# Filler matmuls around the second absolute-maximum spread in the feed-forward tail, between the last gate/up chunk and the down projection

A Trainium2 kernel in raw Bass, reviewed for correctness before it was run.

## The reference

~~~python
import numpy as np
import jax
import jax.numpy as jnp
def _softmax(x, axis=-1):
    return jax.nn.softmax(x, axis=axis)
def _gelu(x):
    return jax.nn.gelu(x, approximate=True)
def _silu(x):
    return jax.nn.silu(x)
def _sigmoid(x):
    return jax.nn.sigmoid(x)
def _layernorm(x, axis=-1, eps=1e-05):
    m = jnp.mean(x, axis=axis, keepdims=True)
    v = jnp.var(x, axis=axis, keepdims=True)
    return (x - m) / jnp.sqrt(v + eps)
def _scatter_add(tgt, idx, src, axis=0):
    return tgt.at[idx].add(src)
def _segment_sum(src, seg, n):
    return jax.ops.segment_sum(src, seg, n)
kernel_name = 'mk_flamingo_gated_d1_seqx_r4_4389c5'
def setup_inputs(seed: int=0):
    np.random.seed(seed)
    _w = jnp.asarray
    def _rec_inputs():
        import jax
        import jax.numpy as jnp
        _rk = jax.random.key(seed)
        x = 7.22e-05 + 1 * jax.random.normal(jax.random.fold_in(_rk, 1), (8, 256, 256), jnp.float32)
        _lenS = 256 - jax.random.randint(jax.random.fold_in(_rk, 7), (8,), 0, max(1, 256 // 4) + 1, jnp.int32)
        _lenS2 = 256 - jax.random.randint(jax.random.fold_in(_rk, 8), (8,), 0, max(1, 256 // 4) + 1, jnp.int32)
        _ctx_1024P = jax.random.normal(jax.random.fold_in(_rk, 11), (8, 16, 256), jnp.float32)
        _ctx_1024c = jax.random.dirichlet(jax.random.fold_in(_rk, 511), 0.3 * jnp.ones((16,), jnp.float32), (8, 256))
        _ctx_1024t = jnp.einsum('bsk,bkd->bsd', _ctx_1024c, _ctx_1024P)
        _ctx_1024t = _ctx_1024t * jax.lax.rsqrt(jnp.mean(jnp.square(_ctx_1024t)) + 1e-12) * 0.953939
        ctx_1024 = 4.13588e-05 + 0.999923 * (_ctx_1024t + 0.3 * jax.random.normal(jax.random.fold_in(_rk, 611), (8, 256, 256), jnp.float32))
        _validS = jnp.arange(256)[None, :] < _lenS[:, None]
        _validS2 = jnp.arange(256)[None, :] < _lenS2[:, None]
        _causal = jnp.tril(jnp.ones((256, 256), dtype=bool))
        mask_BxS2_bf1 = jnp.ones((8, 256), dtype=bool)
        mask_BxSxS2_bf1 = jnp.ones((8, 256, 256), dtype=bool)
        _g = jax.random.normal(jax.random.fold_in(_rk, 9001), (2, 1), jnp.float32)
        _g = jnp.sign(_g) * jnp.maximum(jnp.abs(_g), 1.0) + (_g == 0) * 1.0
        g_xattn = _g[0]
        g_ffn = _g[1]
        return (x, ctx_1024, mask_BxS2_bf1, mask_BxSxS2_bf1, g_xattn, g_ffn)
    x, ctx_1024, mask_BxS2_bf1, mask_BxSxS2_bf1, g_xattn, g_ffn = _rec_inputs()
    def _L0_xattn_setup():
        import jax, jax.numpy as jnp
        import numpy as np
        N, L, E, H = (4, 512, 256, 16)
        D = E // H
        key = jax.random.key(seed)
        ks = jax.random.split(key, 8)
        s = 1.0 / np.sqrt(E)
        return {'Q': jax.random.normal(ks[0], (N, L, E), jnp.float32), 'K': jax.random.normal(ks[1], (N, L, E), jnp.float32), 'V': jax.random.normal(ks[2], (N, L, E), jnp.float32), 'Wq': jax.random.normal(ks[3], (E, E), jnp.float32) * s, 'Wk': jax.random.normal(ks[4], (E, E), jnp.float32) * s, 'Wv': jax.random.normal(ks[5], (E, E), jnp.float32) * s, 'Wo': jax.random.normal(ks[6], (E, E), jnp.float32) * s, 'bo': jax.random.normal(ks[7], (E,), jnp.float32) * s, 'padding_mask': jnp.ones((N, L), dtype=bool), 'attention_mask': jnp.ones((N, L, L), dtype=bool)}
    _L0_xattn_all = _L0_xattn_setup()
    _L0_xattn_in = {k: v for k, v in _L0_xattn_all.items() if k in ('Wq', 'Wk', 'Wv', 'Wo', 'bo')}
    del _L0_xattn_all
    def _L0_ffn_setup():
        import jax, jax.numpy as jnp
        import numpy as np
        QMAX = 127.0
        def _ste_round(v):
            return v + jax.lax.stop_gradient(jnp.round(v) - v)
        def _act_fake_quant(x, clip_factor):
            scale = jax.nn.sigmoid(clip_factor) * jnp.max(jnp.abs(x)) / QMAX
            return jnp.clip(_ste_round(x / scale), -QMAX - 1.0, QMAX) * scale
        def _weight_fake_quant(w):
            scale = jnp.max(jnp.abs(w), axis=1, keepdims=True) / QMAX
            return jnp.clip(_ste_round(w / scale), -QMAX - 1.0, QMAX) * scale
        key = jax.random.key(seed)
        k1, k2, k3, k4 = jax.random.split(key, 4)
        B, S, H, I = (8, 2048, 256, 704)
        return {'x': jax.random.normal(k1, (B, S, H), dtype=jnp.float32), 'clip_x': jnp.full((1,), 4.0, dtype=jnp.float32), 'clip_down': jnp.full((1,), 4.0, dtype=jnp.float32), 'w_gate': jax.random.normal(k2, (I, H), dtype=jnp.float32) * 0.02, 'w_up': jax.random.normal(k3, (I, H), dtype=jnp.float32) * 0.02, 'w_down': jax.random.normal(k4, (H, I), dtype=jnp.float32) * 0.02}
    _L0_ffn_all = _L0_ffn_setup()
    _L0_ffn_in = {k: v for k, v in _L0_ffn_all.items() if k in ('clip_x', 'clip_down', 'w_gate', 'w_up', 'w_down')}
    del _L0_ffn_all
    return {'x': x, 'ctx_1024': ctx_1024, 'mask_BxS2_bf1': mask_BxS2_bf1, 'mask_BxSxS2_bf1': mask_BxSxS2_bf1, 'g_xattn': g_xattn, 'g_ffn': g_ffn, 'L0_xattn_Wq': _L0_xattn_in['Wq'], 'L0_xattn_Wk': _L0_xattn_in['Wk'], 'L0_xattn_Wv': _L0_xattn_in['Wv'], 'L0_xattn_Wo': _L0_xattn_in['Wo'], 'L0_xattn_bo': _L0_xattn_in['bo'], 'L0_ffn_clip_x': _L0_ffn_in['clip_x'], 'L0_ffn_clip_down': _L0_ffn_in['clip_down'], 'L0_ffn_w_gate': _L0_ffn_in['w_gate'], 'L0_ffn_w_up': _L0_ffn_in['w_up'], 'L0_ffn_w_down': _L0_ffn_in['w_down']}
def reference(x, ctx_1024, mask_BxS2_bf1, mask_BxSxS2_bf1, g_xattn, g_ffn, L0_xattn_Wq, L0_xattn_Wk, L0_xattn_Wv, L0_xattn_Wo, L0_xattn_bo, L0_ffn_clip_x, L0_ffn_clip_down, L0_ffn_w_gate, L0_ffn_w_up, L0_ffn_w_down):
    import jax
    import jax.numpy as jnp
    def _L0_xattn_ref(Q, K, V, Wq, Wk, Wv, Wo, bo, padding_mask, attention_mask):
        import jax, jax.numpy as jnp
        import numpy as np
        N, L, E, H = (4, 512, 256, 16)
        D = E // H
        n, lq, e = Q.shape
        q = jnp.einsum('nle,fe->nlf', Q, Wq).reshape(n, lq, H, D).transpose(0, 2, 1, 3)
        k = jnp.einsum('nle,fe->nlf', K, Wk).reshape(n, -1, H, D).transpose(0, 2, 1, 3)
        v = jnp.einsum('nle,fe->nlf', V, Wv).reshape(n, -1, H, D).transpose(0, 2, 1, 3)
        attn = jnp.einsum('nhqd,nhkd->nhqk', q, k) / jnp.sqrt(jnp.asarray(D, q.dtype))
        neg_inf = jnp.asarray(-jnp.inf, attn.dtype)
        attn = jnp.where(padding_mask[:, None, :, None], attn, neg_inf)
        attn = jnp.where(attention_mask[:, None], attn, neg_inf)
        p = jax.nn.softmax(attn, axis=-1)
        out = jnp.einsum('nhqk,nhkd->nhqd', p, v)
        out = out.transpose(0, 2, 1, 3).reshape(n, lq, e)
        return jnp.einsum('nle,fe->nlf', out, Wo) + bo
    def _L0_ffn_ref(x, clip_x, clip_down, w_gate, w_up, w_down):
        import jax, jax.numpy as jnp
        import numpy as np
        QMAX = 127.0
        def _ste_round(v):
            return v + jax.lax.stop_gradient(jnp.round(v) - v)
        def _act_fake_quant(x, clip_factor):
            scale = jax.nn.sigmoid(clip_factor) * jnp.max(jnp.abs(x)) / QMAX
            return jnp.clip(_ste_round(x / scale), -QMAX - 1.0, QMAX) * scale
        def _weight_fake_quant(w):
            scale = jnp.max(jnp.abs(w), axis=1, keepdims=True) / QMAX
            return jnp.clip(_ste_round(w / scale), -QMAX - 1.0, QMAX) * scale
        xq = _act_fake_quant(x, clip_x[0])
        gate = jnp.einsum('bsh,ih->bsi', xq, _weight_fake_quant(w_gate))
        up = jnp.einsum('bsh,ih->bsi', xq, _weight_fake_quant(w_up))
        h = _act_fake_quant(jax.nn.silu(gate) * up, clip_down[0])
        return jnp.einsum('bsi,hi->bsh', h, _weight_fake_quant(w_down))
    x = x + jnp.tanh(g_xattn[0]) * _L0_xattn_ref(_layernorm(x, axis=-1), ctx_1024, ctx_1024, L0_xattn_Wq, L0_xattn_Wk, L0_xattn_Wv, L0_xattn_Wo, L0_xattn_bo, mask_BxS2_bf1, mask_BxSxS2_bf1)
    x = x + jnp.tanh(g_ffn[0]) * _L0_ffn_ref(_layernorm(x, axis=-1), L0_ffn_clip_x, L0_ffn_clip_down, L0_ffn_w_gate, L0_ffn_w_up, L0_ffn_w_down)
    return x
_drawn_inputs = setup_inputs
def setup_inputs(seed=0):
    import zlib
    import numpy as np
    out = dict(_drawn_inputs(seed))
    spreads = {}
    factors = {}
    for name, (base, spread) in spreads.items():
        noise = np.random.default_rng([zlib.crc32(name.encode()), seed]).standard_normal(out[name].shape)
        drawn = base * np.exp(spread * noise) if base else spread * noise
        out[name] = jnp.asarray(drawn.astype(out[name].dtype))
    for name, factor in factors.items():
        out[name] = (out[name] * factor).astype(out[name].dtype)
    return out
~~~

## The kernel before

This version passed the check below.

Parts that the change does not touch are left out, as marked.

~~~python
from contextlib import ExitStack
import concourse.bass as bass
from concourse import mybir
P = 128
ALU = mybir.AluOpType
ACT = mybir.ActivationFunctionType
AX = mybir.AxisListType
F32 = mybir.dt.float32
BF16 = mybir.dt.bfloat16
U8 = mybir.dt.uint8
I8 = mybir.dt.int8
MAGIC = 12582912.0
QMAX = 127.0
MASKED = 1e30
EPS = 1e-5
class Chain:
    def __init__(self, engine, sem):
        self.engine, self.sem, self.base, self.n = engine, sem, 0, 0
    def then(self, instruction):
        instruction.then_inc(self.sem, 1)
        self.n += 1
        return self.base + self.n
# ... lines 23 to 34 left out
def flamingo_block(nc, x, ctx_in, mask_rows, mask_full, g_xattn, g_ffn, Wq, Wk, Wv, Wo, bo,
                   clip_x, clip_down, w_gate, w_up, w_down, out):
    B, S, E = x.shape
    I = w_gate.shape[0]
    H = 16
    D = E // H
    EC = E // P
    QC = S // P
    NT = B * QC
    T = B * S
    IC = -(-I // P)
    ILAST = I - (IC - 1) * P
    GROUPS = H // 4
    TERM_GROUPS = ((0, 3, 0), (3, 2, 1), (5, 1, 2))
    HI, MID, LO = (0, 2), (1, 1), (2, 0)
    KR = 6 * D
    KM = KR + 2
    HH = H // 2
    NB = S // 32
    NCH = 4
    CW = T // NCH
    CT = CW // P
    ONTO = 5
    AHEAD = 2
    PE_AT = {"max_tr": 1, ("pv", 1): H + 1, ("out", 1): 2 * H + 3, "next_max_tr": 9, ("pv", 0): 9,
             ("out", 0): H + 11}
    DVE_AT = {("row_max", 0): 3 * H + 12, ("turn", 1): H + 4, ("rec", 1): H + 5, ("back", 1): H + 9,
              ("stats", 0): 2 * H + 12, ("stats", 1): 2 * H + 12, ("turn", 0): 12,
              ("rec", 0): 13, ("means", 0): 2 * H + 13, ("back", 0): H + 3}
    ACT_AT = {"max": 1, ("scaled", 1): 2 * H + 3, "next_max": 9, ("scaled", 0): H + 11}
    PE_LAST = {"max_tr": 1, ("pv", 1): H + 1, ("out", 1): 2 * H + 2, ("out", 0): H + 7, ("out", 2): H + 8, ("pv", 0): 10}
    ACT_LAST = {"max": 1, ("scaled", 1): 2 * H + 2, ("scaled", 0): H + 7, ("scaled", 2): H + 8}
    RING, LAST = ([slot for h in range(H) for slot in (("exp", h), *(what for what, at in places.items() if at % H == h
# ... lines 68 to 70 left out
    POOL_CHUNKS, DVE_CHUNKS = (1, 4), (0, 2, 3, 5)
    SCALE = float(D) ** -0.5
    assert E == 2 * P and S == 2 * P and D == 16 and CW == 512
    scratch = nc.dram_tensor("qk_parts", (B, 10, E, S), BF16).ap()
# ... lines 75 to 77 left out
    with ExitStack() as stack:
        def sb(name, shape, dt=F32):
            return stack.enter_context(nc.sbuf_tensor(name, shape, dt))
        def pb(name, shape, dt=F32):
            return stack.enter_context(nc.psum_tensor(name, shape, dt))
        def sem(name):
            return stack.enter_context(nc.semaphore(name))
# ... lines 85 to 172 left out
        bank_o = pb("bank_o", [P, 512])
        bank_m = bank_a[:, 2]
        spare = (bank_o, bank_m)
        x_in = [sem(f"x_in{p}") for p in range(2)]
        c_in = [sem(f"c_in{p}") for p in range(2)]
# ... lines 178 to 223 left out
        G, CLIP, TG, EXPC, SIG = (scal[:, n:n + 2] for n in (0, 2, 4, 6, 8))
# ... lines 225 to 543 left out
        def _(act):
# ... lines 545 to 592 left out
            def max_copy(b, half, start=False):
                act.wait_ge(mt_done, 2 * b + half + 1)
                if not start:
                    act.wait_ge(mp_done, 2 * b + half - 1)
                src = bank_m if start and not half else ring_bank(b - 1 + half, "max_tr" if half else "next_max_tr")
                act.activation(max_f[:, half], src[0:HH, 0:S], ACT.Copy).then_inc(mf_done, 1)
            weight_pieces = [(wgu_rows[0:r, g, c], wgu_int[0:r, g, c], g * IC + c, r) for g in range(2) for c in range(IC)
# ... lines 600 to 698 left out
            def xq_copy(n):
                act.wait_ge(xq_tr, n)
                act.activation(xq_t[:, :, bass.ds(n * CW, CW)],
                               bank_m[:].bitcast(BF16).rearrange("p (k t) -> p k t", k=EC), ACT.Copy
                               ).then_inc(xq_t_ready, 1)
            def silus(n, copy=True):
# ... lines 705 to 734 left out
        def _(dve):
# ... lines 736 to 819 left out
            dve.wait_ge(full_counted, 1)
            chain.step(dve.tensor_tensor(poison[:], mask_sum[:], bank_m[:, 0:NT], ALU.min))
            dve.tensor_copy(full_rows[:], bank_m[:, NT:NT + 1]).then_inc(full_ready, 1)
            dve.wait_ge(tanhs, 2)
            dve.tensor_scalar(tg_bo[:], tg_bo[:], TG[:, 0:1], None, ALU.mult).then_inc(tg_ready, 1)
# ... lines 825 to 978 left out
            dve.wait_ge(amax_spread, 1)
            chain.step(dve.tensor_reduce(AMAX, bank_m[:, 0:P], axis=AX.X, op=ALU.max))
            chain.step(dve.tensor_scalar(S_X, AMAX, SIG[:, 0:1], 1.0 / QMAX, ALU.mult, ALU.mult))
            dve.reciprocal(INV_X, S_X).then_inc(scale_ready, 1)
# ... lines 983 to 1014 left out
            dve.wait_ge(amax_spread, 2)
            chain.step(dve.tensor_reduce(HMAX, bank_m[:, 0:P], axis=AX.X, op=ALU.max))
            chain.step(dve.tensor_scalar(S_H, HMAX, SIG[:, 1:2], 1.0 / QMAX, ALU.mult, ALU.mult))
            dve.reciprocal(INV_H, S_H).then_inc(h_scale_ready, 1)
# ... lines 1019 to 1047 left out
        def _(pe):
# ... lines 1049 to 1097 left out
            def project(b, p, j, ahead=True, between=None, first=None):
# ... lines 1099 to 1120 left out
                if ahead:
                    x_tr(b + 2, p, j + 1)
            def unread(n, to=bank_b[:, 3, 0:P]):
                for _ in range(n):
                    mm(to, ident_b[:], ident_b[:], start=True, stop=True)
            unread(40)
            weight_tr(0)
            weight_tr(1)
            unread(8)
            x_tr(0, 0, 0)
            def second_batch():
# ... lines 1132 to 1140 left out
            for c in range(QC):
                tr(bank_m[:, 0:NT].rearrange("p (b c) -> p c b", c=QC)[:, c], pad_f[:, c], ident_f[0:B, 0:B])
            mm(bank_m[:, NT:NT + 1], ones_f[:], mask_all[:], start=True, stop=True).then_inc(full_counted, 1)
            project(5, 1, 2)
            def project_and_scores(b, p, j, first, masked):
                def scores(n):
                    early_scores(first + n, masked)
                    if first and n == 1:
                        max_tr(0, 0, 0, bank_m, (w_ready, 4))
                project(b, p, j, ahead=False, between=scores)
                for n in range(6, HH):
                    scores(n)
            def ffn_weights(n):
                if n == 0:
                    pe.wait_ge(w_whole, 9)
                    pe.wait_ge(max_done, B * H)
                bank = bank_b[:, n % 2].bitcast(BF16)
                if 2 <= n < 8:
                    pe.wait_ge(wq_ready_dve, n - 1)
                elif n >= 8:
                    pe.wait_ge(wq_ready, n - 7)
                if n < 6:
                    g = n // 3
                    for k in range(EC):
                        for a in range(2):
                            c = 2 * (n % 3) + a
                            r = P if c < IC - 1 else ILAST
                            done = tr(bank[:, (2 * k + a) * P:(2 * k + a) * P + r],
                                      wgu_b[0:r, g, c, k * P:(k + 1) * P], ident_b[0:r, 0:r])
                else:
                    cs = ((0, 1), (2, 3), (4,), (5,))[n - 6]
                    for a, c in enumerate(cs):
                        r = P if c < IC - 1 else ILAST
                        for f in range(EC):
                            done = tr(bank[0:r, a * E + f * P:a * E + (f + 1) * P],
                                      wd_b[:, f, c * P:c * P + r], ident_b[:])
                done.then_inc(wq_tr, 1)
            def attend(masked):
                def scores_for_max(b, p, j, h):
                    if h % 4 == 0:
                        pe.wait_ge(stack_in[p][h // 4], 48 * j + 48)
                    pe.wait_ge(max_done, H * b + h - 3)
                    for c in range(QC):
                        to = bank_b[:, h % 4, c * S:(c + 1) * S]
                        done = mm(to, q_st[0:KR, p, h, c * P:(c + 1) * P], k_st[0:KR, p, h], start=True,
                                  stop=not masked)
                        if masked:
                            done = mm(to, ident_b[:], mask_bias[:, tile(b * QC + c)].squeeze(1), start=False, stop=True)
                    done.then_inc(a_done, 1)
                def scores_for_exp(b, p, h, known):
                    if h % HH == 0:
                        pe.wait_ge(max_in[h // HH], 32 * b + 32)
                    used = ring_free(b, ("exp", h), known)
                    if used:
                        pe.wait_ge(*used)
                    for k in range(QC):
                        to = ring_bank(b, ("exp", h))[:, k * S:(k + 1) * S]
                        done = mm(to, k_st[0:KM, p, h, k * P:(k + 1) * P], q_st[0:KM, p, h], start=True,
                                  stop=not masked)
                        for c in range(QC if masked else 0):
                            done = mm(to[:, c * P:(c + 1) * P],
                                      mask_bias[:, tile(b * QC + c), k * P:(k + 1) * P].squeeze(1), ident_b[:],
                                      start=False, stop=(c == QC - 1))
                    done.then_inc(s_done, 1)
                def product_with_v(b, p, g, start=False):
                    if g == 0:
                        pe.wait_ge(v_ready, b + 1)
                    pe.wait_ge(exp_done, H * b + 4 * g + 4)
                    if g % 2 == 0 and not start:
                        pe.wait_ge(turn_done, 2 * b + g // 2)
                    for k in range(QC):
                        for n in range(4):
                            h = 4 * g + n
                            done = mm(bank_o[n * 2 * D:(n + 1) * 2 * D, g % 2 * S:(g % 2 + 1) * S], v_cur[:, p, k, h],
                                      probabilities(h)[:, k], start=(k == 0), stop=(k == QC - 1))
                    done.then_inc(pv_done, 1)
                def project_out(b, p, c, to, used):
                    if used:
                        pe.wait_ge(*used)
                    pe.wait_ge(at_done, 2 * b + 2)
                    for f in range(EC):
                        done = mm(to[:, 0:E], att_t[:, p, f, c * P:(c + 1) * P], w_t[:, 3, f],
                                  start=(f == 0), stop=(f == EC - 1))
                    done.then_inc(wo_done, 1)
                def other(what, b, p, of, q, known):
                    if what == "max_tr":
                        max_tr(b, p, 1, ring_bank(b, what), ring_free(b, what, known))
                    elif what == "next_max_tr":
                        max_tr(b + 1, 1 - p, 0, ring_bank(b, what), ring_free(b, what, known))
                    elif what[0] == "out":
                        project_out(of, q, min(what[1], 1), ring_bank(b, what), ring_free(b, what, known))
                    else:
                        for g in range(2 * what[1], 2 * what[1] + 2):
                            product_with_v(of, q, g, known == 0 and g == 0)
                def step(b, p, j, known=2 * B, ahead=True, after=True):
                    for h in range(H):
                        scores_for_exp(b, p, h, known)
                        if h + AHEAD < H:
                            if ahead:
                                scores_for_max(b + 1, 1 - p, j + p, h + AHEAD)
                        elif after:
                            scores_for_max(b + 2, p, j + 1, h + AHEAD - H)
                        for what, of, q in at_head(PE_AT if ahead else PE_LAST, h, b, p, known, ahead):
                            other(what, b, p, of, q, known)
                            if not ahead and what == "max_tr":
                                ffn_weights(0)
                                ffn_weights(1)
                        if not ahead and h == H - 2:
                            product_with_v(b, p, 2)
                        if not ahead and h in (6, 9, 11, 12):
                            ffn_weights({6: 2, 9: 3, 11: 4, 12: 5}[h])
                project_and_scores(6, 0, 3, 0, masked)
                project_and_scores(7, 1, 3, HH, masked)
                pe.wait_ge(ones_rows, 1)
                pe.wait_ge(res_done, 2 * B + 2)
                pe.wait_ge(v_stored, B + 1)
                for h in range(AHEAD):
                    scores_for_max(1, 1, 0, h)
                step(0, 0, 0, 0)
                step(1, 1, 0, 1)
                with pe.Fori(0, 2) as i:
                    step(i * 2 + 2, 0, i + 1)
                    step(i * 2 + 3, 1, i + 1)
                step(6, 0, 3, 6, after=False)
                step(7, 1, 3, 7, ahead=False, after=False)
                ffn_weights(6)
                ffn_weights(7)
                pe.wait_ge(turn_done, 2 * B)
                product_with_v(7, 1, 3)
                ffn_weights(8)
                for f in range(EC):
                    pe.wait_ge(at_done, 2 * B - 1 + f)
                    if f:
                        pe.wait_ge(hat_done, 3)
                        pe.wait_ge(out_scaled_done, QC * (B - 1))
                    for c in range(QC):
                        done = mm(bank_b[:, 2 + c, 0:E], att_t[:, 1, f, c * P:(c + 1) * P], w_t[:, 3, f],
                                  start=(f == 0), stop=(f == EC - 1))
                        if f == EC - 1:
                            done.then_inc(wo_done, 1)
                    if f == 0:
                        weight_scales()
                ffn_weights(9)
                feed_forward()
            def spread(to, column):
                return tr(to, column.to_broadcast([P, P]), ident_f[:])
            def weight_scales():
                pe.wait_ge(turn_done, 2 * B + 1)
                pe.wait_ge(diag_ready, 1)
                pe.wait_ge(poison_sum, 1)
                mm(bank_o[:, 0:E], ones_f[:], wd_diag[:].rearrange("p c e -> p (c e)"), start=True, stop=True)
                spread(bank_o[:, E:E + P], PSUM_).then_inc(diag_done, 1)
            def feed_forward():
                for f in range(EC):
                    for t in range(CT):
                        done = tr(bank_a[:, f, t * P:(t + 1) * P], v_all[:, t, f * P:(f + 1) * P], ident_f[:])
                    done.then_inc(hat_tr, 1)
                pe.wait_ge(wq_ready_dve, 6)
                pe.wait_ge(wq_ready, 4)
                unread(32, bank_b[:, 1, 0:P])
                pe.wait_ge(x2_done, QC * B)
                pe.wait_ge(amax_part, 1)
                spread(bank_m[:, 0:P], TMP).then_inc(amax_spread, 1)
                unread(16, bank_b[:, 1, 0:P])
                def xq_transpose(n):
                    pe.wait_ge(xq_ready, n)
                    bank = bank_m[:].bitcast(BF16)
                    for k in range(EC):
                        for t in range(CT):
                            done = tr(bank[:, k * CW + t * P:k * CW + (t + 1) * P], xq_b[:, n, t, k * P:(k + 1) * P],
                                      ident_b[:])
                    done.then_inc(xq_tr, 1)
                up_banks = (bank_b[:, 3], bank_a[:, 0], bank_a[:, 1])
                def first_product():
                    for half in range(2):
                        pe.wait_ge(*((xq_first, 1), (xq_t_ready, 1))[half])
                        for g, (to, free, done) in enumerate(((bank_b[:, 0], (silu_done, 1), gate_done),
                                                              (up_banks[0], product_free(0, 0), up_done))):
                            pe.wait_ge(*free)
                            alone(pe)
                            for k in range(EC):
                                cols = slice(half * 2 * P, (half + 1) * 2 * P)
                                last = mm(to[:, cols], wgu_t[:, g, k, 0:P], xq_t[:, k, cols],
                                          start=(k == 0), stop=(k == EC - 1))
                            if half == 1:
                                last.then_inc(done, 1)
                def gate_up(n, first=0, ahead=True):
                    pe.wait_ge(xq_t_ready, n + 1)
                    for c in range(first, IC):
                        r, u = (P if c < IC - 1 else ILAST), n * IC + c
                        for g, (to, free, done) in enumerate((
                                (bank_b[0:r, c % 3], (silu_done, u + 1), gate_done),
                                (up_banks[c % 3][0:r], up_free(n, c), up_done))):
                            pe.wait_ge(*free)
                            alone(pe)
                            for k in range(EC):
                                last = mm(to, wgu_t[:, g, k, c * P:c * P + r], xq_t[:, k, bass.ds(n * CW, CW)],
                                          start=(k == 0), stop=(k == EC - 1))
                            last.then_inc(done, 1)
                        if ahead and c == 2:
                            xq_transpose(n + 1)
                first_product()
                gate_up(0, first=1)
                for n in range(1, NCH - 1):
                    gate_up(n)
                gate_up(NCH - 1, ahead=False)
                pe.wait_ge(amax_part, 2)
                spread(bank_m[:, 0:P], TMP2).then_inc(amax_spread, 1)
                def down_tile(b, c, to):
                    pe.wait_ge(hq_ready, b + 2 if b else c + 1)
                    for f in range(IC):
                        last = mm(to, hq[:, f, bass.ds(b * S + c * P, P)], wd_t[:, f],
                                  start=(f == 0), stop=(f == IC - 1))
                    return last
                def down(b, bank):
                    pe.wait_ge(y_scaled, b + 1)
                    for c in range(QC):
                        last = down_tile(b, c, bank_b[:, bank, c * E:(c + 1) * E])
                    last.then_inc(down_done, 1)
                pe.wait_ge(pad_zero, 2)
                for b in range(B - 1):
                    down(b, b % 4)
                pe.wait_ge(y_scaled, B)
                down_tile(B - 1, 0, bank_b[:, 3, 0:E]).then_inc(down_done, 1)
                down_tile(B - 1, 1, bank_a[:, 0, 0:E]).then_inc(down_done, 1)
            pe.wait_ge(full_ready, 1)
            weight_tr(3)
            full = pe.value_load(full_rows[0:1, 0:1], min_val=0, max_val=P * S)
            with pe.If(full == P * S):
                attend(False)
            with pe.Else():
                attend(True)
_INS = ['x', 'ctx_1024', 'mask_BxS2_bf1', 'mask_BxSxS2_bf1', 'g_xattn', 'g_ffn', 'L0_xattn_Wq', 'L0_xattn_Wk',
        'L0_xattn_Wv', 'L0_xattn_Wo', 'L0_xattn_bo', 'L0_ffn_clip_x', 'L0_ffn_clip_down', 'L0_ffn_w_gate',
        'L0_ffn_w_up', 'L0_ffn_w_down']
def kernel(**inputs):
    import numpy as _np
    import concourse.bacc as _bacc
    from concourse import mybir as _mybir
    from concourse.bass_utils import run_bass_kernel_spmd as _run
    nc = _bacc.Bacc("TRN2", target_bir_lowering=False, num_devices=1)
    arrays, args = {}, []
    for name in _INS:
        a = _np.ascontiguousarray(inputs[name])
        if a.dtype == _np.bool_:
            a = a.view(_np.uint8)
        arrays[f"in_{name}"] = a
        args.append(nc.dram_tensor(f"in_{name}", a.shape, _mybir.dt.from_np(a.dtype), kind="ExternalInput").ap())
    shape = inputs['x'].shape
    out = nc.dram_tensor("out_0", shape, _mybir.dt.float32, kind="ExternalOutput").ap()
    flamingo_block(nc, *args, out)
    r = _run(nc, [arrays], core_ids=[0])
    return r.results[0]["out_0"]
~~~

## The change

PE waits for the maximum of the hidden activations after the last gate/up product, and again while the hidden scale is derived and the first tiles are quantised. The change fills both waits with identity matmuls whose results nobody uses, so that the PE clock stays warm for the down projection. It follows the filler already placed around the first spread. The results go to columns 256 to 383 of `bank_m`, which are outside the columns that hold the spread.

~~~diff
--- before.py
+++ after.py
@@ -1343,10 +1343,12 @@
                 gate_up(0, first=1)
                 for n in range(1, NCH - 1):
                     gate_up(n)
                 gate_up(NCH - 1, ahead=False)
+                unread(24, bank_m[:, 2 * P:3 * P])
                 pe.wait_ge(amax_part, 2)
                 spread(bank_m[:, 0:P], TMP2).then_inc(amax_spread, 1)
+                unread(12, bank_m[:, 2 * P:3 * P])
                 def down_tile(b, c, to):
                     pe.wait_ge(hq_ready, b + 2 if b else c + 1)
                     for f in range(IC):
                         last = mm(to, hq[:, f, bass.ds(b * S + c * P, P)], wd_t[:, f],
~~~

## The check

The check is the build for the chip, then a run in the instruction-level simulator with its race detector on. The run must end, and the outputs must be finite and agree with the reference within bounds. The ways it can end:

A. it passes
B. a data race: two accesses to the same memory (SBUF, PSUM or DRAM) that nothing orders, a PSUM bank conflict among them
C. a semaphore race: a wait that different increments can meet, or an increment or clear that is not ordered with a wait and can change what the wait sees
D. deadlock or hang: instructions wait on each other for ever, whether the build finds the cycle, the simulator stops, or the run times out
E. NaN or inf turns up in an output or on the way
F. wrong values: finite, but they differ from the reference by more than the check allows
G. a read of memory that was never written or still holds another tile's data, or an access out of bounds
H. the build refuses the kernel: no space, an operand or instruction that the hardware rules do not allow, or a check of the builder such as low-precision accumulation
I. the chip stops the program with an error

## The review, before the run

The change adds only PE instructions: 24 matmuls before `pe.wait_ge(amax_part, 2)` and 12 after `spread(bank_m[:, 0:P], TMP2).then_inc(amax_spread, 1)`. All write `bank_m[:, 2 * P:3 * P]`. `bank_m` is `bank_a[:, 2]`, a single 512-column fp32 bank.

**Riskiest: the second group against the DVE read.**
- DVE waits for `amax_spread` to reach 2, then runs `dve.tensor_reduce(HMAX, bank_m[:, 0:P], axis=AX.X, op=ALU.max)`.
- The spread that releases DVE is immediately followed on PE by 12 matmuls into the same bank, on all 128 partitions. No wait stands between them.
- The next PE wait is `pe.wait_ge(pad_zero, 2)`, followed by `y_scaled` and `hq_ready` in `down`. All of these come after the 12 matmuls, so nothing orders the fillers after the reduce.
- The columns are disjoint: 0 to 127 are read and 256 to 383 are written. The bank and all four quadrants are shared.
- The PSUM page of the Trainium skill makes bank × quadrant the unit of exclusion. A PE write with a VectorE read there is a collision even at disjoint columns, and colliding reads mostly return wrong data.
- The overlap is real in time. Twelve 128-column matmuls take about 12 × 56 ns = 0.67 µs when warm, and about 1.3 µs when cold. DVE starts as soon as the semaphore arrives.

The surrounding code avoids this pattern:
- After the first spread the filler is `unread(16, bank_b[:, 1, 0:P])`, a different bank from the one DVE reduces.
- `product_with_v` waits for `turn_done` before it rewrites either half of `bank_o`.
- The last two `down_tile` calls go to `bank_b[:, 3]` and `bank_a[:, 0]`, so one can be read while the other is written.

**First group (24 matmuls).**
- The last data in `bank_m` is the transpose of chunk 3. ACT copies it out in `xq_copy`, which increments `xq_t_ready`.
- `gate_up(3)` opens with `pe.wait_ge(xq_t_ready, n + 1)`, that is 4, so the copy has finished.
- The earlier DVE reduce of `bank_m[:, 0:P]` precedes the x scale, which precedes `xq_ready`. This group is ordered.

**Gate and up banks.** ACT and DVE may still be reading `bank_b[:, 0..2]`, `bank_b[:, 3]` and `bank_a[:, 0..1]`. `bank_m` is none of these.

**After the change.** The `down` tiles use `bank_b` and `bank_a[:, 0]`. No shown code reads columns 256 to 383 afterwards.

**Semaphores.** `unread` increments nothing and waits for nothing. `amax_spread` still reaches 2 with the same two increments, and `amax_part` is unchanged. No cycle can arise from these lines.

**Accumulation bits.** Each filler uses `start=True, stop=True`, which clears bits over the bank but not data. The spread is one finished transpose and nothing later accumulates onto it. In a serial execution the values are unchanged.

**Shapes and dtypes.** `ident_b` is a bf16 128 × 128 operand already used this way. The target is 128 fp32 columns inside one bank, so build and bounds are fine.

**Uninitialised reads.** None are added. `ident_b` is long since written and the filler results are never consumed.

The place that deserves least trust is `unread(12, bank_m[:, 2 * P:3 * P])`. It would pass only if the race detector compared PSUM accesses by bytes and not by bank.

Chances: A 27%, B 67%, C 1%, D 1%, E 0.5%, F 1.5%, G 1%, H 0.5%, I 0.5%.

Forecast: B.

## The result

The version failed with a data race.

~~~text
PsumBankConflict: PSUM bank conflict (core 0): DVE READ(bank_a) and the earlier PE WRITE(bank_a) both use PSUM bank 2, partitions 0-31, and nothing orders them: the earlier instruction is PE instruction #1315 and engine DVE is only synchronized with PE instructions through #1303. Two engines may not access one 2048-byte PSUM bank within the same 32-partition quadrant at the same time, reads included and whether or not their bytes overlap (here partitions 0-127 on PE and 0-127 on DVE): the bank is one single-ported RAM per partition and the hardware does not arbitrate. On trn2 the NEFF runs to completion and NRT reports TRAINIUM_NC_ERROR_TYPE_PSUM_COLLISION (NRT_EXEC_COMPLETED_WITH_ERR, code 1004), a colliding read can return corrupted data and a colliding Activation or DVE write is mostly dropped; measured for every pairing of a PE write, an Activation read or write and a DVE read or write in one block, clean across quadrants and across banks. Order the two with a semaphore wait, or put them on different banks. (neuron-cc's scheduler fences such pairs, in a pass concourse does not run; Tile serializes the accesses to each PSUM bank.)
Prior Instruction I-4422 :  PE Matmult out=[dt.float32@bank_a_set+1280:[[1536, 128], [1, 128]]] in=[dt.bfloat16@ident_b_set:[[128, 128], [1, 128]], dt.bfloat16@ident_b_set:[[128, 128], [1, 128]]] start_tensor_calc=True stop_tensor_calc=True tile_size=(128, 128) tile_position=(0, 0) 
Current Instruction I-2556 : DVE TensorReduce wait:S[amax_spread]>=2 out=[dt.float32@scal_set+13:[[24, 128], [1, 1]]] in=[dt.float32@bank_a_set+1024:[[1536, 128], [1, 128]]] op=AluOpType.max axis=AxisListType.X  update:S[dve_chain]++1
~~~

## The repair

A later version passed the same check. Against the failing version:

~~~diff
--- before.py
+++ after.py
@@ -1338,22 +1338,22 @@
                                           start=(k == 0), stop=(k == EC - 1))
                             last.then_inc(done, 1)
                         if ahead and c == 2:
                             xq_transpose(n + 1)
                 first_product()
                 gate_up(0, first=1)
                 for n in range(1, NCH - 1):
                     gate_up(n)
                 gate_up(NCH - 1, ahead=False)
-                unread(24, bank_m[:, 2 * P:3 * P])
+                unread(24, bank_o[:, 0:P])
                 pe.wait_ge(amax_part, 2)
                 spread(bank_m[:, 0:P], TMP2).then_inc(amax_spread, 1)
-                unread(12, bank_m[:, 2 * P:3 * P])
+                unread(12, bank_o[:, 0:P])
                 def down_tile(b, c, to):
                     pe.wait_ge(hq_ready, b + 2 if b else c + 1)
                     for f in range(IC):
                         last = mm(to, hq[:, f, bass.ds(b * S + c * P, P)], wd_t[:, f],
                                   start=(f == 0), stop=(f == IC - 1))
                     return last
                 def down(b, bank):
                     pe.wait_ge(y_scaled, b + 1)
                     for c in range(QC):
~~~

## Why

**Cause.** The fault lies in the second filler line:

`unread(12, bank_m[:, 2 * P:3 * P])`

It comes directly after `spread(bank_m[:, 0:P], TMP2).then_inc(amax_spread, 1)`. That increment releases DVE, which runs `dve.tensor_reduce(HMAX, bank_m[:, 0:P], axis=AX.X, op=ALU.max)` after `dve.wait_ge(amax_spread, 2)`. PE meets no wait between the spread and the twelve fillers. Its next one, `pe.wait_ge(pad_zero, 2)`, comes after them. From the moment the spread completes, PE may write `bank_m` while DVE reads it.

The author-visible separation is by columns: 0 to 127 for the spread, 256 to 383 for the fillers. `bank_m` is `bank_a[:, 2]`, one 2048-byte bank, and both accesses cover partitions 0 to 127. Disjoint columns do not separate two engines on one bank.

**How the message follows.**
- DVE reads at `bank_a_set+1024`, which is column 0 of bank 2.
- PE writes at `bank_a_set+1280`, which is 1024 + 256, so column 256 of the same bank.
- DVE is synchronized with PE through #1303, and the conflicting write is #1315.
- The difference is 12, the number of fillers. That fits #1303 being the spread and #1315 the last filler of the group.

The message calls PE's write the earlier one because the simulator had executed it before the reduce. No semaphore fixes that order.

**The first group was not the cause.** Its 24 matmuls precede the spread on PE. A DVE instruction that has seen the spread's increment is therefore ordered after them. Against the last ACT copy out of `bank_m`, they follow `pe.wait_ge(xq_t_ready, n + 1)`, which is 4 in the last chunk. The message names no conflict with this group.

**The repair.** The line that cures the fault is the second one, now `unread(12, bank_o[:, 0:P])`. `bank_o` is a separate PSUM tensor of 512 fp32 columns, a bank of its own. PE can write it while DVE reduces `bank_m`. No wait was added and the fillers may still run during the reduce. This removes the shared bank itself, so it is a real cure and does not merely silence the checker.

`bank_o` must be free at that point. The last write to it shown before the fillers is in `weight_scales()`, which ends in `diag_done`. The code that reads those results is left out. The later version's passing run shows that the checker found the reuse ordered, but the lines that order it cannot be quoted.

The first repaired line, `unread(24, bank_o[:, 0:P])`, has nothing to do with the reported conflict. Leaving that group in `bank_m` and moving only the twelve was not run.

**What the evidence does not settle.** No timing is shown, so whether the fillers keep the PE clock warm or shorten the kernel is open. The failing run stopped at this conflict, so it says nothing about anything later in the program. The passing run covers that for the repaired version.

## On a chip

Yes, it can do harm on a chip. The PSUM page of the Trainium skill reports that a TensorE write overlapping a VectorE read in one bank and quadrant raises `PSUM_COLLISION`, disjoint columns included, and that colliding reads mostly return wrong data. By the code, a corrupted read could give a wrong `HMAX` and so a wrong hidden quantisation scale; this kernel was not run on a chip.

## The review in hindsight

The review was right, in both the letter and the line. The deciding step was to place the release and the fillers in PE order: "The spread that releases DVE is immediately followed on PE by 12 matmuls into the same bank, on all 128 partitions. No wait stands between them." It then judged the pair by bank and quadrant and not by column. It also compared the new line with the filler after the first spread, `unread(16, bank_b[:, 1, 0:P])`, which targets a different bank from the one being reduced.

Splitting the two groups was also right: the 24 are ordered by coming before the spread, the 12 are not.

One small step rests on lines that are not printed: "The earlier DVE reduce of `bank_m[:, 0:P]` precedes the x scale, which precedes `xq_ready`." Code that is shown gives some support, since `xq_transpose` already wrote `bank_m` behind `pe.wait_ge(xq_ready, n)` in the version that passed. The forecast did not depend on it.

## What to carry to other kernels

When filler or other unread matmuls are added, check the PSUM bank they write against every engine that may be reading or writing that bank then; unused columns of a busy bank are not a free place. Look hardest at PE work placed just after the instruction whose increment releases a reader, because that wait orders the reader only after the PE work up to the increment. The same filler can be safe ahead of the increment and a race behind it. Moving the filler to another bank can remove the conflict without a new wait; check for that bank too which engines may be using it, whether it holds data still to be read, and whether an accumulation group is open in it.
